# A change to a kernel

A Trainium2 kernel in raw Bass. Each change is traced through the code before it is run; then its result is given, and at the end why.

## The inputs

From the reference program:

~~~python
kernel_name = 'mk_decoder_preln_d2_seqx_r4_01ad80'
~~~

The reference program's inputs, by name, type and shape:

~~~text
x: float32 [2, 1024, 256]
ctx_768: float32 [2, 77, 192]
mask_BxS2_bf1: bool [2, 77]
L0_attn_w_qkv: float32 [768, 256]
L0_attn_w_proj: float32 [256, 256]
L0_xattn_Wq: float32 [256, 256]
L0_xattn_Wk: float32 [192, 256]
L0_xattn_Wv: float32 [192, 256]
L0_xattn_Wo: float32 [256, 256]
L0_ffn_Wg: float32 [256, 8]
L0_ffn_bg: float32 [8]
L0_ffn_We: float32 [8, 256, 256]
L0_ffn_be: float32 [8, 256]
L1_attn_Wi: float32 [256, 256]
L1_attn_bi: float32 [256]
L1_attn_Wh: float32 [256, 256]
L1_attn_bh: float32 [256]
L1_xattn_wq: float32 [256, 256]
L1_xattn_bq: float32 [256]
L1_xattn_wk: float32 [192, 256]
L1_xattn_bk: float32 [256]
L1_xattn_wv: float32 [192, 256]
L1_xattn_bv: float32 [256]
L1_xattn_wo: float32 [256, 256]
L1_xattn_bo: float32 [256]
L1_ffn_router_w: float32 [16, 256]
L1_ffn_correction_bias: float32 [16]
L1_ffn_gate_w: float32 [16, 256, 64]
L1_ffn_up_w: float32 [16, 256, 64]
L1_ffn_down_w: float32 [16, 64, 256]
L1_ffn_shared_gate_w: float32 [512, 256]
L1_ffn_shared_up_w: float32 [512, 256]
L1_ffn_shared_down_w: float32 [256, 512]
~~~

## The kernel

This version passes the check below. Parts that the changes do not touch are left out, as marked.

~~~python
from contextlib import ExitStack
import numpy as np
import concourse.bass as bass
from concourse import mybir
F32 = mybir.dt.float32
BF16 = mybir.dt.bfloat16
F16 = mybir.dt.float16
F32R = mybir.dt.float32r
U8 = mybir.dt.uint8
ALU = mybir.AluOpType
ACT = mybir.ActivationFunctionType
AX = mybir.AxisListType
P = 128
B, S, D = 2, 1024, 256
# ... lines 15 to 17 left out
HG = 4
# ... lines 19 to 29 left out
MH = HID // P
MS = 512 // P
class Prog:
    def __init__(self, nc, ctx):
        self.nc, self.ctx, self.stage = nc, ctx, ""
        self.sems = []
    def sb(self, name, shape, dt=F32, ctx=None):
        return (ctx or self.ctx).enter_context(self.nc.sbuf_tensor(self.stage + name, shape, dt))
    def sem(self, name):
        self.sems.append(self.nc.alloc_semaphore(name=name))
# ... lines 40 to 48 left out
def constants(g):
# ... lines 50 to 58 left out
    zeroed, filled = g.sem("zeroed"), g.sem("filled")
    with nc.Block() as block:
        @block.vector
        def _(v):
            for t, value in ((g.ident, 0.0), (g.identb, 0.0), (g.mask_qk, 0.0), (g.mask_kq, 0.0), (g.neg_half, -0.5),
                             (g.tie8, 1.0), (g.tie16, 1.0), (g.sel_pair, 0.0)):
                v.memset(t[:], value).then_inc(zeroed, 1)
        @block.gpsimd
        def _(pool):
            pool.wait_ge(zeroed, 8)
            for t in (g.ident, g.identb):
                pool.affine_select(out=t[:], in_=t[:], compare_op=ALU.not_equal, fill=1.0, base=0,
                                   pattern=[[-1, P]], channel_multiplier=1).then_inc(filled, 1)
            pool.affine_select(out=g.mask_qk[:], in_=g.mask_qk[:], compare_op=ALU.is_ge, fill=-BIG, base=0,
                               pattern=[[-1, P]], channel_multiplier=1).then_inc(filled, 1)
            pool.affine_select(out=g.mask_kq[:], in_=g.mask_kq[:], compare_op=ALU.is_ge, fill=-BIG, base=0,
                               pattern=[[1, P]], channel_multiplier=-1).then_inc(filled, 1)
            for t, e in ((g.tie8, E0), (g.tie16, E1)):
                pool.affine_select(out=t[:], in_=t[:], compare_op=ALU.is_ge, fill=0.0, base=-1,
                                   pattern=[[1, e], [-1, e]], channel_multiplier=0).then_inc(filled, 1)
            for n in range(2):
                pool.affine_select(out=g.sel_pair[:].rearrange("p m (a i) -> p m a i", a=2),
                                   in_=g.sel_pair[:].rearrange("p m (a i) -> p m a i", a=2),
                                   compare_op=ALU.not_equal, fill=1.0, base=-QD * n,
                                   pattern=[[-2, MH - MS], [-1, 2], [0, 64]], channel_multiplier=1).then_inc(filled, 1)
                pool.wait_ge(filled, 7 + n)
class Rehearsal:
    def __init__(self):
        self.waits, self.signals = [], []
    def wait_ge(self, sem, count):
        self.waits.append((sem, count))
    def then_inc(self, sem, by):
        self.signals.append((sem, by))
        return self
    def issue(self, *args, **kwargs):
        return self
    matmul = transpose = activation = tensor_tensor = tensor_scalar = scalar_tensor_tensor = issue
    tensor_copy = tensor_reduce = reciprocal = memset = bn_stats = bn_aggr = dma_start = issue
    def result(self):
        waits, signals = self.waits, self.signals
        self.waits, self.signals = [], []
        return waits, signals
class Kind:
    def __init__(self, engine, name, count, cost, rank, after, opens=None, closes=None, chain=None, behind=None):
        self.engine, self.name, self.count, self.cost, self.rank, self.after = engine, name, count, cost, rank, after
        self.opens, self.closes, self.chain, self.behind = opens, closes, chain, behind
        self.next, self.waits, self.ready = 0, None, None
SEEN = {"pe": 0.18, "act": 0.10, "v": 0.06, "pool": 0.15, "sp": 2.0}
PERIOD = 0.79
LATE0 = 0.3
# ... lines 109 to 114 stand in the diff
        self.order = {e: [] for e in SEEN}
        self.bank_of, self.freed = {}, {}
        self.log = []
    def add(self, engine, name, count, cost, rank, after=None, **more):
        if not callable(cost):
            cost = (lambda value: lambda i: value)(cost)
        self.kinds.append(Kind(engine, name, count, cost, rank, SEEN[engine] if after is None else after, **more))
    def make(self, programs, trial):
        reached = {}
# ... lines 124 to 131 stand in the diff
                k.waits, k.signals = trial[k.engine].result()
            t = 0.0
            for sem, count in k.waits:
                times = reached.get(sem.name, ())
                if len(times) < count:
                    return None
                t = max(t, times[count - 1])
            return t
        def expected(e):
            if last_chain is None:
                return None
            start, phase = last_chain
            ahead = [(k.chain(k.next) - phase - 1e-6) % PERIOD for k in by_engine[e] if k.chain and k.next < k.count]
            return start + min(ahead) if ahead else None
        left = sum(k.count for k in self.kinds)
        guarded = True
        while left:
# ... lines 149 to 154 stand in the diff
                    if k.ready is None:
                        k.ready = ready_at(k)
                        if k.ready is None:
                            continue
                    at = max(free[e], k.ready)
                    if k.opens and k.opens(k.next) is not None:
# ... lines 161 to 174 stand in the diff
                guarded = False
                continue
            guarded = True
            if best is None:
                held = [key for key, b in self.bank_of.items() if b not in [r[1] for r in idle] and
                        all(self.bank_of[x] != b for x in list(self.bank_of)[list(self.bank_of).index(key) + 1:])]
                raise ValueError(f"no order found, held {held}: " + ", ".join(
                    f"{k.name} {k.next} of {k.count}" for k in self.kinds if k.next < k.count))
            (at, _, _), k, cost = best
            i, e = k.next, k.engine
            if k.opens and k.opens(i) is not None:
                room = min(idle, key=lambda b: b[0])
# ... lines 187 to 192 stand in the diff
            for n, (sem, by) in enumerate(k.signals):
                after = k.after[n] if isinstance(k.after, tuple) else k.after
                times = reached.setdefault(sem.name, [])
                times += [max(at + cost + after, times[-1] if times else 0.0)] * by
            if k.closes and k.closes(i) is not None:
                sem = k.signals[-1][0]
                idle.append((at + cost + SEEN[e], self.bank_of[k.closes(i)], (sem, len(reached[sem.name]))))
            if k.chain:
                last_chain = (at, k.chain(i))
# ... lines 202 to 217 stand in the diff
NK = S // (2 * P)
MIDDLE = 5 * HALF
MIDDLE_INPUTS = 2 * (MIDDLE // HALF + 1)
TC = 4
CW = TC * P
QW = 2 * P
ROWS = 3 * DH
PARTS = [(0, 0), (0, 1), (1, 0)]
VW = DH + 1
VP = H * VW + QD - VW
NR = MH - MS
MASKED = -65504.0
def tile_of(j):
    c, i, b = j // TC, j // 2 % 2, j % 2
    return c, i, b, b * (S // P) + 2 * c + i
def column(j):
    _, i, b, _ = tile_of(j)
    return P * (2 * b + i)
def both(h):
    return slice(h, h + S // P + 1, S // P)
def halves(o):
    return o[:, 0:D].rearrange("p (k n) -> p k n", k=KD)
class Stage:
    def __init__(self, g, ctx, name, banks, late):
        self.g, self.ctx, self.name, self.nc = g, ctx, name, g.nc
        g.stage = name
        self.plan = Plan(range(len(banks)), late)
        self.banks = banks
        self.ops = {e: {} for e in SEEN}
    def sb(self, name, shape, dt=F32):
        return self.g.sb(name, shape, dt, ctx=self.ctx)
    def sems(self, name, names):
        return {k: self.g.sem(f"{self.name}{name}_{k}") for k in names.split()}
    def add(self, engine, name, op, count, cost, rank, after=None, **more):
        self.ops[engine][name] = op
        self.plan.add(engine, name, count, cost, rank, after, **more)
    def bank(self, *key):
        return self.banks[self.plan.bank_of.get(key, 0)]
    def take(self, pe, *key):
        if self.plan.freed.get(key):
            pe.wait_ge(*self.plan.freed[key])
        return self.bank(*key)
    def run(self, last):
        trial = {e: Rehearsal() for e in SEEN}
        self.plan.make(self.ops, trial)
        order, ops = self.plan.order, self.ops
        with self.nc.Block() as block:
            @block.sync
            def _(sp):
                for name, i in order["sp"]:
                    ops["sp"][name](sp, i)
                for sem, count in last:
                    sp.wait_ge(sem, count)
            @block.tensor
            def _(pe):
                for name, i in order["pe"]:
                    ops["pe"][name](pe, i)
            @block.scalar
            def _(act):
                for name, i in order["act"]:
                    ops["act"][name](act, i)
            @block.vector
            def _(v):
                for name, i in order["v"]:
                    ops["v"][name](v, i)
            @block.gpsimd
            def _(pool):
                for name, i in order["pool"]:
                    ops["pool"][name](pool, i)
class ChunkNorm:
    def __init__(self, st, name, first, end, ready, rank, ring=1, behind=None):
        self.st, self.g, self.name, self.first, self.ready, self.ring = st, st.g, name, first, ready, ring
# ... lines 290 to 294 left out
        r2 = lambda step: lambda h: rank(first + 2 * h) + step
        st.add("v", name + "_sums", self.sums, n, 0.42, r(0.1))
        st.add("v", name + "_moments", self.moments, n, 0.17, r(0.2))
        st.add("v", name + "_eps", self.eps, n // 2, 0.17, r2(0.3))
        st.add("pool", name + "_power", self.power, n // 2, 1.1, r2(0.4))
        st.add("v", name + "_normalise", self.normalise, n, 0.49, r(0.5))
        st.add("pe", name + "_turn", self.turn, n, 0.25, r(0.6), opens=lambda i: (name, i), behind=behind)
    def sums(self, v, i):
        t = tile_of(self.first + i)[3]
        if self.ready(i):
            v.wait_ge(*self.ready(i))
        v.bn_stats(self.g.bn[:, t, :], self.g.x[:, t, :]).then_inc(self.s["sums"], 1)
    def moments(self, v, i):
        t = tile_of(self.first + i)[3]
        v.wait_ge(self.s["sums"], i + 1)
        v.bn_aggr(self.g.mv[:, t, :], self.g.bn[:, t, :]).then_inc(self.s["moments"], 1)
    def eps(self, v, h):
        t = both(self.first // 2 + h)
        v.wait_ge(self.s["moments"], 2 * h + 2)
        v.tensor_scalar(self.g.ve[:, t], self.g.mv[:, t, 1], EPS, None, ALU.add).then_inc(self.s["eps"], 1)
    def power(self, pool, h):
        t = both(self.first // 2 + h)
        pool.wait_ge(self.s["eps"], h + 1)
        pool.tensor_tensor(self.g.rs[:, t], self.g.ve[:, t], self.g.neg_half[:, 0:B], ALU.pow).then_inc(self.s["power"], 1)
    def normalise(self, v, i):
        t = tile_of(self.first + i)[3]
        v.wait_ge(self.s["power"], i // 2 + 1)
        if i >= self.ring:
            v.wait_ge(self.s["turned"], i - self.ring + 1)
        v.tensor_scalar(self.xn[:, i % self.ring], self.g.x[:, t, :], self.g.mv[:, t, 0:1], self.g.rs[:, t:t + 1],
                        ALU.subtract, ALU.mult).then_inc(self.s["xn"], 1)
    def turn(self, pe, i):
        o = self.st.take(pe, self.name, i)
        pe.wait_ge(self.s["xn"], i + 1)
        for k in range(KD):
            last = pe.transpose(o[:, k * P:(k + 1) * P], self.xn[:, i % self.ring, k * P:(k + 1) * P], self.g.ident[:])
        last.then_inc(self.s["turned"], 1)
    def bank(self, i):
        return halves(self.st.bank(self.name, i))
class Recurrence:
    def __init__(self, st, w, first, end, norm, xT, rank):
        self.st, self.g, self.w, self.first, self.end, self.xT, self.norm = st, st.g, w, first, end, xT, norm
        self.s = st.sems("rnn", "started hi_ready full_ready lo_ready summed zeroed injected")
        self.pieces = [(parity, m, k) for parity in range(2) for m in range(KD) for k in range(KD + 1)]
        self.piece_at = {HALF * (h - 1) + 16 + 8 * i + (1 - parity): (h, parity, m, k, i)
                         for h in range(2, NH) for i, (parity, m, k) in enumerate(self.pieces)}
        self.clear_at = {HALF * (h - 1) + 2 + parity: (h, parity) for h in range(2, NH) for parity in range(2)}
# ... lines 342 to 347 stand in the diff
        st.add("v", "sub", self.sub, n - (end == S), lambda i: 0.161 + 0.25 * (first + i in self.clear_at),
               lambda i: rank, after=0.054, chain=lambda i: 0.275)
# ... lines 350 to 356 stand in the diff
        return self.of_step(t)[:, :, :, t // 2 % P]
    def inject(self, pe, h, parity, m, k, first=False):
        o = self.of_step(parity)[:, m, :, 64 * (h % 2):64 * (h % 2) + 64]
        if k < KD:
            x = self.xT[:, h % 3, k].rearrange("p b (t two) -> p b t two", two=2)[:, :, :, parity]
            return pe.matmul(o, self.w.wil[:, k, m * P:(m + 1) * P], x, start=first, stop=False, skip_group_check=True)
        return pe.matmul(o, self.w.bsum[0:1, m * P:(m + 1) * P],
                         self.w.lift_row[0:1, :].rearrange("p (b t) -> p b t", b=B),
                         start=False, stop=True, skip_group_check=True)
    def start(self, pe, _):
        pe.wait_ge(self.norm.s["stored"], 4)
        pe.wait_ge(self.w.s["lifted"], 1)
        pe.wait_ge(self.w.s["b_in"], 1)
        pe.wait_ge(self.w.s["row_in"], 1)
        for h in range(2):
            for parity, m, k in self.pieces:
                last = self.inject(pe, h, parity, m, k, first=h == 0 and m == 0 and k == 0)
        last.then_inc(self.s["started"], 1)
    def product(self, pe, t, a, part, k, m):
        return pe.matmul(self.z(t)[:, m], self.w.whp[:, a, k, m * P:(m + 1) * P],
                         self.g.hp16[:, (t - 1) % 2, part, k, :], start=False, stop=True, skip_group_check=True)
    def hi(self, pe, i):
        t = self.first + i + self.fresh
        if t == 1:
            pe.wait_ge(self.w.s["w_lo"], 1)
        if t - 2 in self.clear_at and t - 2 >= self.first:
            h, parity = self.clear_at[t - 2]
            pe.wait_ge(self.s["zeroed"], 2 * (h - 2) + parity + 1 - self.cleared_before)
        if t > self.first:
            pe.wait_ge(self.s["hi_ready"], t - self.first)
        for k in range(KD):
# ... lines 388 to 393 stand in the diff
            pe.wait_ge(self.s["lo_ready"], t - self.first)
        for k in range(KD):
            for m in range(KD):
                last = self.product(pe, t, 0, 1, k, m)
        last.then_inc(self.s["summed"], 1)
        if t in self.piece_at:
            h, parity, m, k, at = self.piece_at[t]
            pe.wait_ge(self.norm.s["stored"], 2 * h + 2 - self.norm.first)
            last = self.inject(pe, h, parity, m, k)
            if at == len(self.pieces) - 1:
                last.then_inc(self.s["injected"], 1)
    def tanh(self, act, i):
        t = self.first + i
        if t == 0:
            act.wait_ge(self.s["started"], 1)
        else:
            act.wait_ge(self.s["summed"], i + 1 - self.fresh)
        if self.fresh and t >= 4 * HALF and t % HALF == 0:
            act.wait_ge(self.back, 2 * (t // HALF - 4) + 2)
        act.activation(self.g.hp16[:, t % 2, 0], self.z(t), ACT.Tanh, scale=1 / LIFT).then_inc(self.s["hi_ready"], 1)
        act.activation(self.g.hist[:, :, :, t % (4 * HALF)], self.z(t), ACT.Tanh, scale=1 / LIFT
                       ).then_inc(self.s["full_ready"], 1)
    def sub(self, v, i):
        t = self.first + i
        v.wait_ge(self.s["full_ready"], i + 1)
        v.tensor_tensor(self.g.hp16[:, t % 2, 1], self.g.hist[:, :, :, t % (4 * HALF)], self.g.hp16[:, t % 2, 0],
                        ALU.subtract).then_inc(self.s["lo_ready"], 1)
        if t in self.clear_at:
            h, parity = self.clear_at[t]
            v.memset(self.of_step(parity)[:, :, :, 64 * (h % 2):64 * (h % 2) + 64], 0.0).then_inc(self.s["zeroed"], 1)
    def store_input(self, act, i):
        j = self.norm.first + i
        h, b = j // 2, j % 2
        act.wait_ge(self.norm.s["turned"], i + 1)
        if self.fresh and h in (3, 4):
            act.wait_ge(self.s["started"], 1)
        if self.fresh and h >= 5:
            act.wait_ge(self.s["injected"], h - 4)
        act.activation(self.xT[:, h % 3, :, b, :], self.norm.bank(i), ACT.Copy).then_inc(self.norm.s["stored"], 1)
class AddHistory:
    def __init__(self, st, rnn, first, end, rank):
        self.st, self.g, self.rnn, self.first = st, st.g, rnn, first
        self.s = st.sems("back", "turned xup")
        st.add("pe", "back", self.turn, end - first, 0.25, lambda i: rank(first + i), opens=lambda i: ("back", i))
        st.add("v", "hx", self.update, end - first, 0.43, lambda i: rank(first + i) + 0.05, closes=lambda i: ("back", i))
    def turn(self, pe, i):
        o = self.st.take(pe, "back", i)
# ... lines 441 to 444 left out
        at = HALF * (h % 4)
        for k in range(KD):
            last = pe.transpose(o[:, k * P:(k + 1) * P], self.g.hist[:, k, b, at:at + P], self.g.ident[:])
# ... lines 448 to 453 left out
class Merge:
    def __init__(self, st, name, chunks, wo, summed, rank, bo=None, one_row=None, w_in=None):
        self.st, self.g, self.name, self.wo, self.bo, self.one_row, self.summed = st, st.g, name, wo, bo, one_row, summed
# ... lines 457 to 470 left out
        st.add("pe", name + "_turn", self.turn, TC * n, 0.25, t(0.41), opens=lambda j: (name + "b", j),
               behind=[(name + "_y", lambda j: self.K * (j - 1))])
# ... lines 473 to 532 left out
class Projection:
    def __init__(self, st, name, blocks, xT, norm, w_in, block, rank):
        self.st, self.name, self.M, self.xT, self.norm, self.w_in, self.block = st, name, blocks, xT, norm, w_in, block
# ... lines 536 to 538 left out
        M = blocks
        r = lambda step: lambda n: rank(n // M) + step
        st.add("pe", name + "_make", self.make, NK * M * B * KD, 0.43, lambda i: rank(i // (M * B * KD)) + 0.09,
               opens=lambda i: (name, i // (B * KD)) if i % (B * KD) == 0 else None,
               behind=[(norm.name + "_turn", lambda i: TC * (i // (M * B * KD) + 1))])
# ... lines 544 to 587 left out
class SelfAttention:
    def __init__(self, st, w, ln, xT, rank):
        self.st, self.g, self.w, self.rank = st, st.g, w, rank
# ... lines 591 to 613 left out
        self.items.sort(key=lambda item: item[0])
# ... lines 615 to 642 left out
        st.add("pe", "self_scores", self.scores, len(self.score_items), self.score_cost,
               lambda i: of_block(self.score_items[i][0]) + 0.3, opens=lambda i: ("self_s", i),
               behind=[("self_values", lambda i: self.score_items[i][0] - 1)])
# ... lines 646 to 683 left out
    def load_k(self, sp, c):
# ... lines 685 to 688 left out
        for b in range(B):
            for p in range(2):
                for r, (_, part) in enumerate(PARTS):
                    row = 64 * p + DH * r
                    at = CW * c + QW * b
                    sp.dma_start(self.ks[row:row + DH, b, :, QW * c:QW * c + QW],
                                 self.g.k_scr[part, :, at:at + QW].rearrange("(r p d) t -> p d r t", p=2, d=DH)[p]
# ... lines 696 to 700 left out
    def first_pass(self, pe, i):
# ... lines 702 to 706 left out
        for e in range(heads):
            h = head + e
            at = P * n * e
            diagonal = self.is_diagonal(i)
            last = pe.matmul(o[:, at:at + P * n], self.qs[:, h, column(j):column(j) + P],
                             self.ks[:, b, h // 2, P * first:P * first + P * n], start=True, stop=not diagonal)
            if diagonal:
                last = pe.matmul(o[:, at + P * n - P:at + P * n], self.g.identb[:], self.g.mask_qk[:], start=False, stop=True)
# ... lines 715 to 774 left out
    def values(self, pe, n):
# ... lines 776 to 783 left out
        for e in range(HG):
            at = VW * (HG * hg + e)
            last = pe.matmul(o[QD * e:QD * e + QD, QW * b + first:QW * b + QW], self.va[:, b * (S // P) + kb, at:at + QD],
                             self.pr[:, n % 2, e, first:QW], start=kb == 0, stop=kb == 2 * c + 1,
                             tile_position=(0, QD * e), skip_group_check=True)
        last.then_inc(self.s["pv"], 1)
class CrossAttention:
    def __init__(self, st, name, w, ln, xT, scr, rank, first=None):
        self.st, self.g, self.name, self.w, self.rank = st, st.g, name, w, rank
# ... lines 793 to 805 left out
        st.add("pool", name + "_fill", self.fill, 3, 3.0, lambda i: early(i) + 100, behind=first)
# ... lines 807 to 824 left out
        st.add("pe", name + "_scores", self.scores, 2 * len(self.units), 0.23, lambda i: of_unit(i // 2) + 0.3,
               opens=lambda i: (name + "s", i), behind=[(name + "_values", lambda i: i // 2 - 1)])
# ... lines 827 to 969 left out
    def values(self, pe, u):
# ... lines 971 to 976 left out
        for e in range(HG):
            at = VW * (HG * hg + e)
            last = pe.matmul(o[QD * e:QD * e + QD, QW * b:QW * b + QW], self.vc[0:M2, b, at:at + QD],
                             self.pr[0:M2, u % 2, e, :], start=True, stop=True, tile_position=(0, QD * e),
                             skip_group_check=True)
        last.then_inc(self.s["pv"], 1)
class LinearExperts:
    STEPS = 13
    def __init__(self, st, w, ln, xT, rank):
        self.st, self.g, self.w, self.ln, self.xT = st, st.g, w, ln, xT
# ... lines 987 to 990 left out
        self.s = st.sems("lin", "gates chain gexp wT wTkept made bias mixed")
        r = lambda step: lambda c: rank(c) + step
        S_ = self.STEPS
        st.add("pe", "lin_gates", self.gates, 2 * NH, 0.2, lambda j: rank(j // TC) + 0.1,
               opens=lambda j: ("lin_gates", j // TC) if j % TC == 0 else None,
               behind=[("n4_turn", lambda j: TC * (j // TC + 1))])
# ... lines 997 to 1001 left out
        st.add("pe", "lin_make", self.make, 2 * NH * E0 * KD, 0.43, lambda i: rank(i // (E0 * KD * TC)) + 0.2,
               opens=lambda i: ("lin", i // (2 * KD)) if i % (2 * KD) == 0 else None,
               behind=[("lin_turn", lambda i: i // (E0 * KD * TC) + 1), ("lin_bias", lambda i: i // (E0 * KD))])
        st.add("pe", "lin_bias", self.bias, 2 * NH, 0.43, lambda j: rank(j // TC) + 0.21, opens=lambda j: ("lin_b", j),
               behind=[("lin_make", lambda j: E0 * KD * j)])
# ... lines 1007 to 1013 left out
    def gates(self, pe, j):
# ... lines 1015 to 1019 left out
        at = E0 * (column(j) // P)
        acc(pe, o[:, at:at + E0], [(self.xT[:, k, column(j):column(j) + P], self.w.wg[:, k, :]) for k in range(KD)]
            ).then_inc(self.s["gates"], 1)
    def route(self, v, i):
# ... lines 1024 to 1031 left out
        if i:
            v.wait_ge(self.s["chain"], i)
        self.route_step(v, c, step).then_inc(self.s["chain"], 1)
# ... lines 1035 to 1064 left out
    def exp(self, act, c):
        act.wait_ge(self.s["chain"], self.STEPS * c + 9)
        act.activation(self.gate[:], self.gate[:], ACT.Exp).then_inc(self.s["gexp"], 1)
    def turn(self, pe, c):
        o = self.st.take(pe, "lin_w", c)
        pe.wait_ge(self.s["chain"], self.STEPS * (c + 1))
# ... lines 1071 to 1093 left out
    def mix(self, v, i):
# ... lines 1095 to 1103 left out
        v.wait_ge(self.s["chain"], self.STEPS * (j // TC + 1))
# ... lines 1105 to 1108 left out
class GatedExperts:
    STEPS = 32
    def __init__(self, st, w, ln, rank, out):
        self.st, self.g, self.w, self.ln = st, st.g, w, ln
# ... lines 1113 to 1123 left out
        self.s = st.sems("gat", "xh xl logits ex chain cT cph cpl cleared made th sv hm spread hc down fx stored")
# ... lines 1125 to 1133 left out
        st.add("pe", "gat_logits", self.logits, TC * n, 0.5, of_tile(0.06),
               opens=lambda j: ("gat_logits", j // TC) if j % TC == 0 else None,
               behind=[(ln.name + "_turn", lambda j: TC * (j // TC + 1))])
# ... lines 1137 to 1143 left out
        st.add("pe", "gat_make", self.make, n * MH * 12, 0.228, lambda i: rank(i // (12 * MH)) + 0.2,
               opens=lambda i: ("gat", i // 6) if i % 6 == 0 else None,
               behind=[("gat_down", lambda i: TC * (i // 12 - 2))])
# ... lines 1147 to 1149 left out
        st.add("pe", "gat_spread", self.spread, n * NR, 0.22, lambda i: rank(i // NR) + 0.22,
               opens=lambda i: ("gat_s", i),
               behind=[("gat_make", lambda i: 12 * (MH * self.routed[i][0] + self.routed[i][1] + 1))])
# ... lines 1153 to 1165 left out
    def keep_low(self, v, j):
        v.wait_ge(self.s["xh"], j + 1)
        at = column(j)
        v.tensor_tensor(self.xl[:, :, at:at + P], self.ln.bank(j), self.xh[:, :, at:at + P], ALU.subtract
                        ).then_inc(self.s["xl"], 1)
    def logits(self, pe, j):
# ... lines 1172 to 1176 left out
        at, p = column(j), column(j) // P
        acc(pe, o[:, E1 * p:E1 * p + E1],
            [(x[:, k, at:at + P], wt[:, k, :])
             for x, wt in ((self.xh, self.w.wr_hi), (self.xh, self.w.wr_lo), (self.xl, self.w.wr_hi))
             for k in range(KD)]).then_inc(self.s["logits"], 1)
    def exp(self, act, c):
        act.wait_ge(self.s["logits"], TC * (c + 1))
        if c:
            act.wait_ge(self.s["chain"], self.STEPS * (c - 1) + 1)
        act.activation(self.ex[:], self.st.bank("gat_logits", c)[:, 0:TC * E1].rearrange("p (t e) -> p t e", e=E1),
                       ACT.Exp, scale=-1.0).then_inc(self.s["ex"], 1)
    def route(self, v, i):
# ... lines 1189 to 1195 left out
        if i:
            v.wait_ge(self.s["chain"], i)
        self.route_step(v, step).then_inc(self.s["chain"], 1)
# ... lines 1199 to 1255 left out
    def turn_comb(self, pe, c):
        o = self.st.take(pe, "gat_c", c)
        pe.wait_ge(self.s["chain"], self.STEPS * (c + 1))
# ... lines 1259 to 1273 left out
    def make(self, pe, i):
        c, m = self.blocks[i // 12]
        j, at = i // 6 % 2, i % 6
        o = self.st.bank("gat", i // 6)
        if at == 0:
# ... lines 1279 to 1281 left out
        wt, x = ((self.w.w_hi[j], self.xh), (self.w.w_lo[j], self.xh), (self.w.w_hi[j], self.xl))[at // KD]
        k = at % KD
        last = pe.matmul(o[:], wt[:, k, m * P:(m + 1) * P], x[:, k, :], start=at == 0, stop=at == 5)
        if at == 5:
# ... lines 1286 to 1301 left out
        v.scalar_tensor_tensor(out=self.hT[:, i % 3, :], in0=self.th[:, i % 3, :], scalar=0.5,
                               in1=self.st.bank("gat", 2 * i + 1)[:], op0=ALU.mult, op1=ALU.mult
                               ).then_inc(self.s["hm"], 1)
    def spread(self, pe, i):
        c, m = self.routed[i]
        o = self.st.take(pe, "gat_s", i)
        pe.wait_ge(self.s["cpl"], c + 1)
        pe.matmul(o[:], self.g.sel_pair[0:QD + E1, m - MS, :], self.cps[0:QD + E1, :], start=True, stop=True
                  ).then_inc(self.s["spread"], 1)
    def weigh(self, v, i):
        c, m = self.routed[i]
        n = MH * c + m
        v.wait_ge(self.s["hm"], n + 1)
        v.wait_ge(self.s["spread"], i + 1)
        v.tensor_tensor(self.hT[:, n % 3, :], self.hT[:, n % 3, :], self.st.bank("gat_s", i)[:], ALU.mult
                        ).then_inc(self.s["hc"], 1)
    def down(self, pe, i):
        c, m, p = i // (MH * TC), i // TC % MH, i % TC
        n = MH * c + m
        o = self.st.bank("gat_d", c, p // 2)
        if m == 0 and p % 2 == 0:
            o = self.st.take(pe, "gat_d", c, p // 2)
        if i == 0:
            pe.wait_ge(*self.w.w_in)
        if p == 0 and m < MS:
            pe.wait_ge(self.s["hm"], n + 1)
        if p == 0 and m >= MS:
            pe.wait_ge(self.s["hc"], NR * c + m - MS + 1)
        last = pe.matmul(o[:, D * (p % 2):D * (p % 2) + D], self.hT[:, n % 3, P * p:P * p + P], self.w.wd[:, m, :],
                         start=m == 0 and p % 2 == 0, stop=m == MH - 1, skip_group_check=True)
        if p == TC - 1:
            last.then_inc(self.s["down"], 1)
    def update(self, v, j):
        x, p = self.g.x[:, tile_of(j)[3], :], column(j) // P
        v.wait_ge(self.s["down"], MH * (j // TC + 1))
        v.tensor_tensor(x, self.st.bank("gat_d", j // TC, p // 2)[:, D * (p % 2):D * (p % 2) + D], x, ALU.add
                        ).then_inc(self.s["fx"], 1)
    def store(self, sp, h):
        sp.wait_ge(self.s["fx"], 2 * h + 2)
        sp.dma_start(self.ov[:, both(h), :], self.g.x[:, both(h), :]).then_inc(self.s["stored"], 16)
class Weights:
    pass
def recurrence_weights(g, st, a):
    w = Weights()
    w.wil, w.whp = g.sb("wil", [P, KD, D]), g.sb("whp", [P, 2, KD, D], F16)
    w.bsum, w.lift_row = g.sb("bsum", [1, D]), g.sb("lift_row", [1, P])
    w.s = st.sems("rw", "wi_in wh_in bias_in lifted w_hi w_lo b_in row_in")
# ... lines 1349 to 1355 stand in the diff
        w.s = st.sems("w", "w_in wo_in va_ones qs_zeros ks_ones ctx_in q_in mask8_in mask_in mask_neg rows experts_in")
        x_in = [g.sem(f"f_x_in{c}") for c in range(NK)]
        xT1, xT2, xT4, xT3 = sb("xT1", [P, KD, CW]), sb("xT2", [P, KD, CW]), sb("xT4", [P, KD, CW]), g.xT3
        w.wqkv, w.wo = sb("wqkv", [P, KD, 3 * D]), sb("wo", [P, KD, D])
        w.zero_row = sb("zero_row", [1, CW], F16)
        wx = Weights()
        wx.wq, wx.wo = sb("x_wq", [P, KD, D]), sb("x_wo", [P, KD, D])
        wx.bq = wx.bv = wx.bo = wx.one_row = None
        wx.ones16, wx.mask_neg = sb("ones16", [1, M2], F16), sb("mask_neg", [1, B * M2], F16)
        mask8, mask_row = sb("mask8", [P, B * M2], U8), sb("mask_row", [P, B * M2])
        wx.mask_row, wx.zero_row = mask_row, w.zero_row
        wx.ctx_in, wx.q_in = (w.s["ctx_in"], 48), (w.s["q_in"], 32)
        wx.mask_in, wx.rows_in = (w.s["mask_in"], 1), (w.s["rows"], 2)
        we = Weights()
        we.wg, we.we, we.be, we.bg = sb("wg", [P, KD, E0]), sb("we", [P, KD, E0 * D]), sb("be", [E0, D]), sb("bg", [P, E0])
        we.experts_in = (w.s["experts_in"], 16 * (3 + KD))
        def rank(base):
            return lambda c: 1000 * c + base
        def tile_rank(base):
            return lambda j: 1000 * (j // TC) + base
        ln1 = ChunkNorm(st, "n1", 0, 2 * NH, lambda i: (x_in[i // TC], 32), tile_rank(0), ring=2,
                        behind=[("qk_make", lambda i: 16 * (i // TC)), ("self_v", lambda i: KD * TC * (i // TC))])
        attn = SelfAttention(st, w, ln1, xT1, rank(10))
        ln2 = ChunkNorm(st, "n2", 0, 2 * NH, lambda i: (attn.merge.s["xup"], i + 1), tile_rank(20),
                        behind=[("xq_make", lambda i: 8 * (i // TC))])
        early = attn.pr[:].rearrange("p a h n -> p (a h n)")
        wx.wk = early[0:CK, 0:2 * D].rearrange("p (k n) -> p k n", k=2)
        wx.wv = early[0:CK, 2 * D:4 * D].rearrange("p (k n) -> p k n", k=2)
        wx.cT = early[0:CK, 4 * D:4 * D + 2 * B * M2].rearrange("p (k n) -> p k n", k=2)
        cross = CrossAttention(st, "x", wx, ln2, xT2, (g.qx_scr, g.kx_scr), rank(30), [("n1_power", lambda i: 2)])
        early_x = cross.pr[:].rearrange("p a h n -> p (a h n)")
        wi = early_x[:, 0:KD * D].rearrange("p (k n) -> p k n", k=KD)
        wh = early_x[:, KD * D:2 * KD * D].rearrange("p (k n) -> p k n", k=KD)
        bb = early_x[0:1, 2 * KD * D:2 * KD * D + 2 * D].rearrange("p (k n) -> p k n", k=2)
        ln4 = ChunkNorm(st, "n4", 0, 2 * NH, lambda i: (cross.merge.s["xup"], i + 1), tile_rank(40),
                        behind=[("lin_make", lambda i: E0 * KD * TC * (i // TC))])
        experts = LinearExperts(st, we, ln4, xT4, rank(50))
        ln3 = ChunkNorm(st, "n3", 0, MIDDLE_INPUTS, lambda i: (experts.s["mixed"], (E0 + 1) * (i + 1)), tile_rank(60))
        rnn = Recurrence(st, rw, 0, MIDDLE, ln3, xT3, -5000)
        rnn.back = AddHistory(st, rnn, 0, 2 * TC, tile_rank(2900)).s["turned"]
        def load_x(sp, c):
            src = a["x"].rearrange("(t p) d -> p t d", p=P)
            for b in range(B):
                at = b * (S // P) + 2 * c
                sp.dma_start(g.x[:, at:at + 2, :], src[:, at:at + 2, :]).then_inc(x_in[c], 16)
        def load(sp, i):
            if i == 0:
# ... lines 1403 to 1447 left out
        def prepare(v, i):
# ... lines 1449 to 1453 left out
                v.tensor_tensor(rw.bsum[:], bb[:, 0, :], bb[:, 1, :], ALU.add).then_inc(rw.s["b_in"], 1)
            if i == 2:
                v.wait_ge(rw.s["w_hi"], 1)
                v.scalar_tensor_tensor(out=rw.whp[:, 1], in0=wh, scalar=LIFT, in1=rw.whp[:, 0], op0=ALU.mult,
                                       op1=ALU.subtract).then_inc(rw.s["w_lo"], 1)
        def lift(act, _):
            act.wait_ge(rw.s["wh_in"], 16)
            act.activation(rw.whp[:, 0], wh, ACT.Copy, scale=LIFT).then_inc(rw.s["w_hi"], 1)
        def store1(act, i):
            c = i // TC
            act.wait_ge(ln1.s["turned"], i + 1)
            if c:
                act.wait_ge(attn.proj.s["made"], 2 * KD * c)
                act.wait_ge(attn.s["vmade"], TC * c)
            act.activation(xT1[:, :, column(i):column(i) + P], ln1.bank(i), ACT.Copy).then_inc(ln1.s["stored"], 1)
        def store2(act, i):
            c = i // TC
            act.wait_ge(ln2.s["turned"], i + 1)
            if c:
                act.wait_ge(cross.proj.s["made"], KD * c)
            act.activation(xT2[:, :, column(i):column(i) + P], ln2.bank(i), ACT.Copy).then_inc(ln2.s["stored"], 1)
        def store4(act, i):
            c = i // TC
            act.wait_ge(ln4.s["turned"], i + 1)
            if c:
                act.wait_ge(experts.s["made"], TC * E0 // 2 * c)
                act.wait_ge(experts.s["gates"], TC * c)
            act.activation(xT4[:, :, column(i):column(i) + P], ln4.bank(i), ACT.Copy).then_inc(ln4.s["stored"], 1)
        def guard_self(act):
            act.wait_ge(cross.s["kmade"], KD)
            act.wait_ge(cross.s["vmade"], B)
        def guard_cross(act):
            act.wait_ge(rw.s["lifted"], 1)
            act.wait_ge(rw.s["b_in"], 1)
            act.wait_ge(rw.s["w_lo"], 1)
        attn.guard, cross.guard = guard_self, guard_cross
        st.add("sp", "load_x", load_x, NK, 1.3, lambda c: -4000 + 1000 * c * (c < 2) + 300 * c, after=5.0)
        st.add("sp", "load", load, 6, 2.0, lambda i: -3900 + 100 * i, after=5.0)
        st.add("pool", "fill", fill, 6, lambda i: (0.3, 7.0, 7.0, 7.0, 0.3, 0.5)[i], lambda i: -3000 + i,
               behind=[("n1_power", lambda i: 2)])
        st.add("v", "fill_v", fill_v, 3, lambda i: (5.0, 0.3, 0.3)[i], lambda i: -3000 + i)
        st.add("v", "prepare", prepare, 3, 0.4, lambda i: -2000 + i)
        st.add("act", "lift", lift, 1, 0.5, lambda i: -2000)
        st.add("act", "n1_store", store1, 2 * NH, 0.35, tile_rank(0.7), closes=lambda i: ("n1", i))
        st.add("act", "n2_store", store2, 2 * NH, 0.35, tile_rank(20.7), closes=lambda i: ("n2", i))
        st.add("act", "n4_store", store4, 2 * NH, 0.35, tile_rank(40.7), closes=lambda i: ("n4", i))
        st.add("act", "n3_store", rnn.store_input, MIDDLE_INPUTS, 0.35, tile_rank(60.7), closes=lambda i: ("n3", i))
# ... lines 1501 to 1507 stand in the diff
        w = Weights()
        w.s = st.sems("w", "ctx_in q_in rows w_in whole_in whole_split wr_split")
        wx = Weights()
        wx.wq, wx.wo, wx.wk, wx.wv = sb("wq", [P, KD, D]), sb("wo", [P, KD, D]), sb("wk", [CK, 2, D]), sb("wv", [CK, 2, D])
        wx.cT, wx.bq, wx.bk = sb("cT", [CK, 2, B * M2]), sb("bq", [P, KD]), sb("bk", [P, KD])
        wx.bv, wx.bo, wx.one_row = sb("bv", [P, D]), sb("bo", [1, D]), sb("one_row", [1, P])
        wx.ones16, wx.zero_row = sb("ones16", [1, M2], F16), sb("zero_row", [1, CW], F16)
        wx.ctx_in, wx.q_in, wx.rows_in, wx.mask_in = (w.s["ctx_in"], 80), (w.s["q_in"], 64), (w.s["rows"], 3), None
        w.w_hi = [sb(f"w_hi{j}", [P, KD, HID], F32R) for j in range(2)]
        w.w_lo = [sb(f"w_lo{j}", [P, KD, HID], F32R) for j in range(2)]
        w.wd, w.work = sb("wd", [P, MH, D]), sb("work", [P, 6, CW])
        w.wr, w.cb = sb("wr", [P, KD, E1]), sb("cb", [P, E1])
        w.wr_hi, w.wr_lo = sb("wr_hi", [P, KD, E1], F32R), sb("wr_lo", [P, KD, E1], F32R)
        w.w_in = (w.s["w_in"], 48)
        whole = w.work[:].rearrange("p a n -> p (a n)").rearrange("p (k n) -> p k n", k=KD)
        xT5 = sb("xT5", [P, KD, CW])
        def rank(base):
            return lambda c: 1000 * c + base
        def tile_rank(base):
            return lambda j: 1000 * (j // TC) + base
        ln3 = ChunkNorm(st, "n3", MIDDLE_INPUTS, 2 * NH, lambda i: None, lambda j: -6000 if j < MIDDLE_INPUTS + 2 else 150 * j)
        rnn = Recurrence(st, rw, MIDDLE, S, ln3, g.xT3, -5000)
        history = AddHistory(st, rnn, 2 * TC, 2 * NH, tile_rank(-500))
        def ready5(i):
            return None if i < 2 * TC else (history.s["xup"], i - 2 * TC + 1)
        ln5 = ChunkNorm(st, "n5", 0, 2 * NH, ready5, tile_rank(10), ring=2,
                        behind=[("xq_make", lambda i: 8 * (i // TC))])
        cross = CrossAttention(st, "x", wx, ln5, xT5, (g.qx_scr, g.kx_scr), rank(30))
        cross.guard = None
        ln6 = ChunkNorm(st, "n6", 0, 2 * NH, lambda i: (cross.merge.s["xup"], i + 1), tile_rank(40),
                        behind=[("gat_make", lambda i: 12 * MH * (i // TC))])
        experts = GatedExperts(st, w, ln6, rank(50), out)
        def load(sp, i):
            if i == 0:
                sp.dma_start(wx.cT[:], a["ctxT"].rearrange("(k p) n -> p k n", p=CK)).then_inc(w.s["ctx_in"], 16)
                sp.dma_start(wx.wk[:], a["L1_xattn_wk"].rearrange("(k p) n -> p k n", p=CK)).then_inc(w.s["ctx_in"], 16)
                sp.dma_start(wx.wv[:], a["L1_xattn_wv"].rearrange("(k p) n -> p k n", p=CK)).then_inc(w.s["ctx_in"], 16)
                sp.dma_start(wx.bv[:], a["L1_xattn_bv"].partition_broadcast(P)).then_inc(w.s["ctx_in"], 16)
                with nc.allow_non_contiguous_dma("256 biases"):
                    sp.dma_start(wx.bk[:], a["L1_xattn_bk"].rearrange("(k p) -> p k", p=P)).then_inc(w.s["ctx_in"], 16)
            if i == 1:
                with nc.allow_non_contiguous_dma("256 biases"):
                    sp.dma_start(wx.bq[:], a["L1_xattn_bq"].rearrange("(k p) -> p k", p=P)).then_inc(w.s["q_in"], 16)
                sp.dma_start(wx.wq[:], a["L1_xattn_wq"].rearrange("(k p) n -> p k n", p=P)).then_inc(w.s["q_in"], 16)
                sp.dma_start(wx.bo[:], a["L1_xattn_bo"].partition_broadcast(1)).then_inc(w.s["q_in"], 16)
                sp.dma_start(wx.wo[:], a["L1_xattn_wo"].rearrange("(k p) n -> p k n", p=P)).then_inc(w.s["q_in"], 16)
# ... lines 1554 to 1598 left out
        st.run([(experts.s["stored"], 16 * NH)])
def decoder(nc, a, out):
    with ExitStack() as ctx:
        g = Prog(nc, ctx)
        g.b0, g.b1, g.b2, g.b3, g.b4, g.b5, g.b6, g.b7 = (
            ctx.enter_context(nc.psum_tensor(f"b{i}", [P, 512], F32)) for i in range(8))
# ... lines 1605 to 1651 left out
~~~

## The check

Each version is built for the chip and then run in the instruction-level simulator with its race detector on. The run must end, and the outputs must be finite and agree with the reference within bounds. A version can fail by a data race, a semaphore race, a deadlock, NaN or inf, wrong values, a read of memory that it has not written, or a refusal by the build. The simulator fills memory that was never written with NaN and refuses most reads of bytes that still belong to an earlier tile. The race detector takes semaphore waits and drains, with what follows from them, as order. Queue order serves between TensorE's matmuls and transposes, except in the row-tile case below; on another engine it does not order a compute instruction's write after an earlier compute instruction's read, whatever the distance. It also counts as data races, when nothing orders them, two engines on one PSUM bank and 32-partition quadrant, reads included; two matmuls from different row tiles of one tiling mode into one bank and quadrant; and two Pool instructions in which different Q7 cores both read or both write the same 16 partitions, the cores being counted from each operand's start partition. A wait on an engine's compute instruction covers its earlier compute instructions. Most reads of SBUF or PSUM bytes last written under another tensor's name are refused, padding included.

## Change 1, to the kernel above

~~~diff
--- before.py
+++ after.py
@@ -109,6 +109,9 @@
 LATE1 = 0.06
 PATIENCE = 6.0
 FULL_CLOCK = 2300
+LEAST_GAP = 0.1
+BURST_STEPS = 32
+BURST = 1.7
 class Plan:
     def __init__(self, banks, late):
         self.kinds, self.banks, self.late = [], list(banks), late
@@ -124,8 +127,13 @@
         idle = [(0.0, b, None) for b in self.banks]
         free = {e: 0.0 for e in SEEN}
         by_engine = {e: [k for k in self.kinds if k.engine == e and k.count] for e in SEEN}
-        placed = {k.name: k for k in self.kinds}
+        by_name = {k.name: k for k in self.kinds}
         last_chain = None
+        run = [0.0]
+        def burst(k):
+            if not k.chain or k.name != "hi" or k.next % BURST_STEPS != BURST_STEPS - 1:
+                return 0.0
+            return max(0.0, BURST - (free["pe"] - run[0]))
         def ready_at(k):
             if k.waits is None:
                 programs[k.engine][k.name](trial[k.engine], k.next)
@@ -149,6 +157,7 @@
             best = None
             for e in SEEN:
                 due = expected(e) if guarded else None
+                more = max((burst(k) for k in by_engine[e] if k.next < k.count), default=0.0)
                 for k in by_engine[e]:
                     if k.next == k.count:
                         continue
@@ -161,14 +170,14 @@
                         if not idle:
                             continue
                         at = max(at, min(idle, key=lambda b: b[0])[0])
-                    if any(placed[name].next < need(k.next) for name, need in k.behind or ()):
+                    if any(by_name[name].next < need(k.next) for name, need in k.behind or ()):
                         continue
                     cost = k.cost(k.next)
                     if due is not None and not k.chain and at < due + 0.4:
-                        slack = self.late + max(0.0, at - k.ready - PATIENCE) * 0.1
+                        slack = max(self.late + max(0.0, at - k.ready - PATIENCE) * 0.1, more)
                         if at + cost > due + slack:
                             continue
-                    key = (at, 0 if k.chain else 1, k.rank(k.next))
+                    key = (at, 0 if k.chain and not burst(k) else 1, k.rank(k.next))
                     if best is None or key < best[0]:
                         best = (key, k, cost)
             if best is None and guarded:
@@ -187,6 +196,18 @@
                 idle.remove(room)
                 self.bank_of[k.opens(i)] = room[1]
                 self.freed[k.opens(i)] = room[2]
+            if e == "pe":
+                gap = at - free[e] if last_chain and by_name["hi"].next else 0.0
+                if gap > LEAST_GAP or burst(k) > LEAST_GAP and by_name["hi"].next:
+                    if gap > LEAST_GAP:
+                        run[0] = free[e]
+                    more = burst(k) if gap <= LEAST_GAP else max(0.0, BURST - gap) * (burst(k) > 0)
+                    at += more
+                    self.order[e].append(("idle", int((max(gap, 0.0) + more) * FULL_CLOCK // 64) * 64))
+                elif gap > 0.05:
+                    run[0] = at
+                if k.chain:
+                    run[0] = at + cost
             self.order[e].append((k.name, i))
             self.log.append((at, cost, e, k.name, i))
             free[e] = at + cost
@@ -202,16 +223,6 @@
             k.next, k.waits, k.ready = i + 1, None, None
             left -= 1
         return free
-    def fill_gaps(self, least):
-        mine = sorted((entry for entry in self.log if entry[2] == "pe"), key=lambda entry: entry[0])
-        filled = []
-        for now, then in zip(mine, mine[1:] + [None]):
-            filled.append((now[3], now[4]))
-            if then and then[3] in ("hi", "lo") and then[4]:
-                gap = then[0] - now[0] - now[1]
-                if gap > least:
-                    filled.append(("idle", int(gap * FULL_CLOCK // 64) * 64))
-        self.order["pe"] = filled
 LIFT = 64.0
 HALF = P
 NH = S // HALF
@@ -342,6 +353,7 @@
         self.cleared_before = sum(t < first for t in self.clear_at)
         n = end - first
         self.fresh = first == 0
+        st.ops["pe"]["idle"] = self.idle
         if self.fresh:
             st.add("pe", "start", self.start, 1, 6.0, lambda i: rank)
         st.add("act", "tanh", self.tanh, n, 0.14, lambda i: rank, after=(0.086, 0.135), chain=lambda i: 0.0)
@@ -350,7 +362,7 @@
         st.add("pe", "hi", self.hi, n - self.fresh, 0.213, lambda i: rank, chain=lambda i: 0.226)
         st.add("pe", "lo", self.lo, n - self.fresh,
                lambda i: 0.117 + 0.27 * (first + i + self.fresh in self.piece_at), lambda i: rank, after=0.177,
-               chain=lambda i: 0.49)
+               chain=lambda i: 0.49, behind=[("hi", lambda i: i + 1)])
     def of_step(self, t):
         return (self.g.b0, self.g.b1)[t % 2][:].rearrange("p (m b t) -> p m b t", m=KD, b=B)
     def z(self, t):
@@ -388,6 +400,11 @@
             for m in range(KD):
                 self.product(pe, t, 0, 0, k, m)
                 self.product(pe, t, 1, 0, k, m)
+    def idle(self, pe, columns):
+        for at in range(0, columns, 512):
+            pe.matmul(self.g.b7[:, 0:min(512, columns - at)], self.w.whp[:, 0, 0, 0:P],
+                      self.w.whp[:].rearrange("p a k n -> p (a k n)")[:, 0:min(512, columns - at)],
+                      start=True, stop=True, skip_group_check=True)
     def lo(self, pe, i):
         t = self.first + i + self.fresh
         if t > self.first:
@@ -1349,7 +1366,7 @@
     return w
 def first_stage(g, a):
     with ExitStack() as ctx:
-        st = Stage(g, ctx, "f_", (g.b2, g.b3, g.b4, g.b5, g.b6, g.b7), LATE0)
+        st = Stage(g, ctx, "f_", (g.b2, g.b3, g.b4, g.b5, g.b6), LATE0)
         nc, sb = g.nc, st.sb
         rw = g.rw = recurrence_weights(g, st, a)
         w = Weights()
@@ -1501,7 +1518,7 @@
         st.run([])
 def second_stage(g, a, out):
     with ExitStack() as ctx:
-        st = Stage(g, ctx, "s_", (g.b2, g.b3, g.b4, g.b5, g.b6, g.b7), LATE1)
+        st = Stage(g, ctx, "s_", (g.b2, g.b3, g.b4, g.b5, g.b6), LATE1)
         nc, sb = g.nc, st.sb
         rw = g.rw
         rw.s = {}
~~~

### Trace

1. The diff, hunk by hunk.
- Constants `LEAST_GAP = 0.1`, `BURST_STEPS = 32`, `BURST = 1.7`.
- `placed` becomes `by_name`; `run` and `burst(k)` are added, non-zero only for kind `hi` at `k.next % 32 == 31`.
- `more` widens `slack` and changes the sort key; planning only.
- For `e == "pe"`, an entry `("idle", columns)` is appended to `self.order["pe"]` ahead of the placed item.
- `fill_gaps` is removed.
- `st.ops["pe"]["idle"] = self.idle` registers the new op in both stages.
- `lo` gets `behind=[("hi", lambda i: i + 1)]`.
- `idle`: matmuls into `g.b7[:, 0:n]`, stationary `whp[:, 0, 0, 0:P]`, moving `whp` flattened, `start=True, stop=True`, no wait, no increment.
- Both stages drop `g.b7` from the bank list: six rotating banks become five (b2 to b6).

2. Are the new operands legal? `whp` is `[P, 2, KD, D]` F16 in SBUF. With `D = 256` and transposes of width `P` over `range(KD)`, KD is 2, so a flattened row holds 2·2·256 = 1024 elements. The moving slice has at most 512 columns and the output at most 512 fp32, one bank. Columns are a multiple of 64. The smallest case, gap just over 0.1, gives `int(230 // 64) * 64` = 192. A gap of 0.5 gives 1150 // 64 = 17, so 1088 columns: matmuls of 512, 512 and 64. Both operands are F16, as in `product`. Nothing here is refused.

3. Which bytes does `idle` read? The flat order is `(a k n)`, so columns 0 to 511 are `whp[:, 0]`, both k. `whp[:, 1]` is never touched. The only printed writer of `whp[:, 0]` is `lift` on ScalarE: `act.activation(rw.whp[:, 0], wh, ACT.Copy, scale=LIFT).then_inc(rw.s["w_hi"], 1)`, under the same tensor name.

4. Can an `idle` entry come before that write is ordered? In the first stage `gap` is 0.0 unless `last_chain and by_name["hi"].next`. The second clause, `burst(k) > LEAST_GAP and by_name["hi"].next`, also needs `hi.next` non-zero. So `hi` item 0 is already in the PE order before any `idle`. With `first = 0`, `fresh` is 1, item 0 has t = 1, and it runs `pe.wait_ge(self.w.s["w_lo"], 1)`. `w_lo` is raised by `prepare` item 2 on VectorE, after `v.wait_ge(rw.s["w_hi"], 1)`. The chain is lift, `w_hi`, prepare, `w_lo`, PE wait, every later PE instruction. The read is ordered behind the write by semaphores alone.

5. Second stage: `rw = g.rw`, `whp` was allocated with `g.sb` in the outer context and survives. `rw.s = {}` shows no weight semaphore is used again, and `hi` there starts at t = 640. The stage is a separate `nc.Block()`, entered after the first; `idle` again follows `hi` item 0, which reads the same bytes. No printed line rewrites `whp`. Concurrent reads of `whp[:, 0]` by `prepare` item 2 have finished by `w_lo`.

6. Does another engine touch b7? After the change `Stage.bank` returns only b2 to b6, and the recurrence uses b0 and b1 through `of_step`. No printed line other than `idle` and the allocation names `g.b7`; lines 1605 to 1651 and several op bodies are left out. In the version before, b7 rotated under the plan, so a direct use outside the plan inside a stage would have collided with it. `idle` writes come from TensorE only, full 128-row tile, in queue order. The Trainium skill, PSUM — Partial Sum Buffer, warns that different row tiles may not write one bank together; all b7 writes use the same tile. Nothing reads b7, so its values, even inf, reach no output.

7. Does `start=True` damage an open group? The same page states that the zero region is the one 2 KiB bank holding the output. The groups kept open across instructions sit in b0, b1 (`inject`, `product` with `start=False`) and in rotating banks (`make` over six items, `down`, `values`). b7 is a tensor of its own, `[P, 512]` F32, one bank. An `idle` between `make` items `at` 2 and 3 clears only b7's bits. Other items already interleave there, and each matmul names its own stationary operand.

8. Neighbours on the PE queue. `idle` carries no increment, so no count moves: `summed` is still raised once per `lo`, and `tanh` waits for `i + 1 - fresh`. The removed `fill_gaps` held no wait; in the version before, no `idle` op was registered, so a call to it would have failed on lookup, which means it was not in use. A final `idle` always precedes a placed PE item, so the queue never ends on it.

9. Order of `hi` and `lo` under the new key. `hi` signals nothing; `tanh` relies on `summed` from `lo` covering the earlier `hi` products of the same step. At `hi.next` = 31, 63, and so on, `burst` gives `hi` priority 1, which could let `lo` item 31 pass it. `behind=[("hi", lambda i: i + 1)]` skips `lo` item i while `hi.next < i + 1`. For i = 0 it needs 1, for i = 31 it needs 32, and for the last first-stage item, 638, it needs 639, the count `640 - 1`. The need is reachable in each case, and the second stage has equal counts of 384. The reverse, `hi` item i + 1 ahead of `lo` item i, is barred by `hi_ready`, which follows `summed`.

10. Deadlock at run time? Each item is placed only when `ready_at` finds all its waits met by items already placed, and `take` waits on `freed`, the closing semaphore of an already placed item. The placement order is a valid global order, and `idle` waits on nothing. A plan that completes therefore runs to its end.

11. Can the plan complete with five banks? If all five are held and every closer depends on an item needing a new bank, `make` raises `no order found`, a refusal at build. Second-stage holders: `gat_d` holds two banks across a chunk's `down` items (`p // 2`). `gat` opens one per six matmuls, two per block. `gat_s` needs one more, and `spread` is placed behind `gat_make` at `12 * (MH * c + m + 1)`. `gat_make` for block n sits behind `gat_down` at `4 * (n - 2)`, so it may run ahead. A state with `gat_d` 2 and `gat` banks 3 is possible, but a `gat` bank appears to be read by the activation and the product `hm` without a new bank; the second bank of a pair is the one that may lack room. Short-lived opens close soon: `n5_turn` and `n3_turn` on a store, `back` on `hx`. The `closes` lines for `gat` (1147 to 1165) are left out, so this cannot be settled from the printed code. The printed `behind` limits show no certain cycle.

12. Does reordering expose an unguarded buffer? The wider slack and fewer banks give a new order on every engine. Printed rings carry semaphores: `xn` by `turned`, `xT1`, `xT2`, `xT4` by `made`, `xT3` by `injected`, `hist` by `back`. `hp16[:, t % 2, 0]` is rewritten by `tanh` after `summed` of step t, which covers `hi` of step t − 1. Guards in the omitted bodies cannot be checked.

13. Weighing. No printed line gives a certain fault. The riskiest new access is the read of `whp[:, 0]` in `idle`, closed by the `by_name["hi"].next` condition together with `pe.wait_ge(self.w.s["w_lo"], 1)`. The remaining risks are a planner refusal with five banks, then a race exposed by the new order. The forecast is a pass.

Verdict before the run: it passes the check (chance of passing: 69 in 100).

### Result

The version passed the check. It also gave the right result on a Trainium2 chip.

## Why change 1 passed

A near version failed with a data race:

~~~text
PsumBankConflict: PSUM bank conflict (core 0): Activation READ(b0) and the earlier PE WRITE(b0) both use PSUM bank 0, partitions 0-31, and nothing orders them: the earlier instruction is PE instruction #1584 and engine Activation is only synchronized with PE instructions through #1568.
Prior Instruction I-2971 :  PE Matmult out=[dt.float32@b0_set+272:[[512, 128], [128, 2]]] in=[dt.float16@hp16_set+10:[[16, 128], [1, 2]], dt.float16@f_whp_set+896:[[1024, 128], [1, 128]]] start_tensor_calc=False stop_tensor_calc=True tile_size=(128, 128) tile_position=(0, 0) 
[cut]
~~~

From that version to this one:

~~~diff
--- before.py
+++ after.py
@@ -363,5 +363,5 @@
         st.add("pe", "lo", self.lo, n - self.fresh,
                lambda i: 0.117 + 0.27 * (first + i + self.fresh in self.piece_at), lambda i: rank, after=0.177,
-               chain=lambda i: 0.49)
+               chain=lambda i: 0.49, behind=[("hi", lambda i: i + 1)])
     def of_step(self, t):
         return (self.g.b0, self.g.b1)[t % 2][:].rearrange("p (m b t) -> p m b t", m=KD, b=B)
~~~

`hi` raises no semaphore. `tanh` reads `self.z(t)` after `act.wait_ge(self.s["summed"], i + 1 - self.fresh)`, and `lo` raises `summed`. That wait covers the `hi` products of a step only when `hi` precedes `lo` on the PE queue.

Before the change the sort key gave that order: `hi` was ready first, and on a tie of `at` both ranked 0 with equal `rank`, so `hi`, added first, won. The new key ranks `hi` 1 where `burst(k)` is non-zero, so `lo` wins such a tie. `behind=[("hi", lambda i: i + 1)]` now holds `lo` item i until `hi` item i is placed.

The near version lacks that clause. Its prior matmul reads `whp` at 896 = 512 + 256 + 128, that is a = 1, k = 1, m = 1. Only `hi` uses a = 1, and this is its last product. The output offset in b0 is 272 = 256 + 16, so `t // 2 % P` is 16 with t even: likely t = 32, item 31, the first burst item. ScalarE is synchronized through #1568 and the write is #1584, so `hi` sat behind `lo`. The reader is likely `tanh`.

The rule is in the message: unordered use of one bank and quadrant by two engines. The Trainium skill, PSUM — Partial Sum Buffer, agrees, and states that matmuls complete in program order. The near version on a chip: not run.

The trace in hindsight. A detail of step 1 is false: `more` widens `slack`, but the sort key is changed by `burst(k)`. Step 9 decided it: it saw that `burst` could let `lo` item 31 pass `hi`, and closed that with the `behind` clause, the one line the near version lacks. Step 13 ranked the `whp[:, 0]` read in `idle` as riskiest and named a race from the new order only in general, not this order of `hi` and `lo`.

Steps 6, 11 and 12 rested on left-out lines; step 8 inferred that `fill_gaps` was unused. The pass settles that the planner finds an order with five banks, that no other engine meets `idle` on b7 unordered, and that the new order exposes no race the detector counts.

To carry over. When a change alters the priorities of a build-time planner, list each producer that raises no semaphore and relies on a later instruction's increment on the same queue. Check that an explicit constraint, not the old sort key, keeps it ahead of that instruction.
